# A change to a kernel

A Trainium2 kernel in Tile. Each change is traced through the code before it is run; then its result is given, and at the end why.

## The inputs

From the reference program:

~~~python
kernel_name = 'mk_conv_preact_d2_conv_nchw64_e1c7c7'
def setup_inputs(seed: int = 0):
    np.random.seed(seed)
    _w = jnp.asarray
    def _rec_inputs():
        import jax
        import jax.numpy as jnp
        _gk = jax.random.key(seed)
        x = -0.0006537 + 1.001 * jax.random.normal(jax.random.fold_in(_gk, 1), (4, 64, 96, 96), jnp.float32)
        return x
    x = _rec_inputs()
    def _L0_conv_setup():
        import jax, jax.numpy as jnp
        import numpy as np
        key = jax.random.key(seed)
        ks = jax.random.split(key, 10)
        B, C, H, W = (4, 64, 96, 96)
        C8 = C // 8
        R = C // 16
        s = 0.05
        return {'x': jax.random.normal(ks[0], (B, C, H, W), dtype=jnp.float32), 'wq': jax.random.normal(ks[1], (C8, C), dtype=jnp.float32) * s, 'bq': jnp.zeros((C8,), dtype=jnp.float32), 'wk': jax.random.normal(ks[2], (C8, C), dtype=jnp.float32) * s, 'bk': jnp.zeros((C8,), dtype=jnp.float32), 'wv': jax.random.normal(ks[3], (C, C), dtype=jnp.float32) * s, 'bv': jnp.zeros((C,), dtype=jnp.float32), 'ca_w1': jax.random.normal(ks[4], (R, C), dtype=jnp.float32) * s, 'ca_w2': jax.random.normal(ks[5], (C, R), dtype=jnp.float32) * s}
    _L0_conv_all = _L0_conv_setup()
    _L0_conv_in = {k: v for k, v in _L0_conv_all.items() if k in ('wq', 'bq', 'wk', 'bk', 'wv', 'bv', 'ca_w1', 'ca_w2', )}
    del _L0_conv_all
    def _L1_conv_setup():
        import jax, jax.numpy as jnp
        import numpy as np
        key = jax.random.key(seed)
        ks = jax.random.split(key, 5)
        B, C_in, C_out, H, W, k = (16, 64, 64, 256, 256, 16)
        scale = 1.0 / (C_in * C_out)
        return {'u': jax.random.normal(ks[0], (B, C_in, H, W), dtype=jnp.float32), 'W_pos_re': scale * jax.random.normal(ks[1], (C_in, C_out, k, k), dtype=jnp.float32), 'W_pos_im': scale * jax.random.normal(ks[2], (C_in, C_out, k, k), dtype=jnp.float32), 'W_neg_re': scale * jax.random.normal(ks[3], (C_in, C_out, k, k), dtype=jnp.float32), 'W_neg_im': scale * jax.random.normal(ks[4], (C_in, C_out, k, k), dtype=jnp.float32)}
    _L1_conv_all = _L1_conv_setup()
    _L1_conv_in = {k: v for k, v in _L1_conv_all.items() if k in ('W_pos_re', 'W_pos_im', 'W_neg_re', 'W_neg_im', )}
    del _L1_conv_all
    return {
        "x": x,
        "L0_conv_wq": _L0_conv_in["wq"],
        "L0_conv_bq": _L0_conv_in["bq"],
        "L0_conv_wk": _L0_conv_in["wk"],
        "L0_conv_bk": _L0_conv_in["bk"],
        "L0_conv_wv": _L0_conv_in["wv"],
        "L0_conv_bv": _L0_conv_in["bv"],
        "L0_conv_ca_w1": _L0_conv_in["ca_w1"],
        "L0_conv_ca_w2": _L0_conv_in["ca_w2"],
        "L1_conv_W_pos_re": _L1_conv_in["W_pos_re"],
        "L1_conv_W_pos_im": _L1_conv_in["W_pos_im"],
        "L1_conv_W_neg_re": _L1_conv_in["W_neg_re"],
        "L1_conv_W_neg_im": _L1_conv_in["W_neg_im"],
    }
~~~

## The kernel

This version passes the check below. Parts that the changes do not touch are left out, as marked.

~~~python
from contextlib import ExitStack
import concourse.bass as bass
import concourse.tile as tile
from concourse import mybir
from concourse._compat import with_exitstack
F32 = mybir.dt.float32
F32R = mybir.dt.float32r
AF = mybir.ActivationFunctionType
ALU = mybir.AluOpType
AX = mybir.AxisListType
PSUM = bass.MemoryType.PSUM
P = 128
B, C, H, W = 4, 64, 96, 96
N = H * W
HALF = N // 2
HIDDEN = B - 1
C8 = C // 8
R = C // 16
KW = 16
KH = 32
NB = 512
NBLK = HALF // NB
NKEY = 2 * NBLK
NCH = N // P
TILES = 2 * NCH
SIZE, HEAD = 7, 4
DIRECT = 12
AHEAD = 6 * SIZE
ALL = B * NBLK * TILES
ENGINES = {mybir.EngineType.PE, mybir.EngineType.Activation, mybir.EngineType.DVE}
LAG = 8
SIDE = 4
STRIP = 8 * W
SQ = 32
NSQ = H // SQ
NSTRIP = HALF // STRIP
ADDED = (4, 5)
APART, APART_LAST = 6, 4
GN_EPS = 1e-5
QK = 4 * C8
FIRST = {"wq": P, "wk": P, "wv": C + 2 * C8, "pav": P, "bq": 1, "bk": 1, "low": 2, "nhalf": 1,
         "bv": P, "bqk": 2 * C8}
SECOND = {"w1": R, "w2": P, "fw": 2 * KW, "fh": 4 * KH, "gh": 2 * H, "gw": 4 * W}
PLACE, _at = {}, 0
for _name, _n in {**FIRST, **SECOND}.items():
    PLACE[_name] = slice(_at, _at + _n)
    _at += _n
NCONST = _at
NFIRST = sum(FIRST.values())
NSLOT = 6
NEARLY = 12
NGROUP = 2
NPICK = 2
PICK = C + 4 * (NPICK - 1)
LATE = {"fw": NSQ * P, "fh": NGROUP * 2 * P, "pick": SIDE * PICK, "gh": 2 * P}
@with_exitstack
def tile_kernel(ctx: ExitStack, tc: tile.TileContext, x, cst, late, spec, out):
    nc = tc.nc
    xf = x.rearrange("b c (e h) w -> b e c (h w)", e=2)
    outf = out.rearrange("b c (e h) w -> b e c (h w)", e=2)
    def read(to, p, cols, queues):
        for e in range(2):
            queues[e].dma_start(to[bass.ts(e, C)], xf[p][e, :, cols])
    def write(p, cols, of, queues):
        for e in range(2):
            queues[e].dma_start(outf[p][e, :, cols], of[bass.ts(e, C)])
    const = ctx.enter_context(tc.tile_pool(name="const", bufs=1))
    xpool = ctx.enter_context(tc.tile_pool(name="xpool", bufs=1))
    small = ctx.enter_context(tc.tile_pool(name="small", bufs=2))
    dram = ctx.enter_context(tc.tile_pool(name="dram", bufs=1, space=bass.MemoryType.DRAM))
    cs = const.tile([P, NCONST], F32, tag="cs", name="cs")
    xs = []
    for p in range(B):
        xt = xpool.tile([P, HALF], F32, tag=f"x{p}", name=f"x{p}")
        step = NB if p == 0 else 3 * NB
        for s in range(HALF // step):
            cols = bass.ts(s, step)
            read(xt[:, cols], p, cols, (nc.sync, nc.scalar if p == 0 else nc.sync))
        if p == 0:
            nc.sync.dma_start(cs[:, :NFIRST], cst[:, :NFIRST])
        xs.append(xt)
    nc.sync.dma_start(cs[:, NFIRST:], cst[:, NFIRST:])
    vTs = [xpool.tile([P, NCH, C], F32, tag=f"vT{i}", name=f"vT{i}") for i in range(2)]
    def named(name, rows=P):
        return cs[:rows, PLACE[name]]
    pav, nhalf, low_sb = named("pav"), named("nhalf"), named("low")
    turn, moved = [0], [None, None]
    def evacuate(dst, src):
        turn[0] ^= 1
        if turn[0]:
            moved[0] = nc.vector.tensor_copy(dst, src)
        else:
            moved[1] = nc.scalar.copy(dst, src)
    def group_stats(stats, bank, name):
        mv = small.tile([P, 2], F32, tag=f"mv_{name}", name=f"mv_{name}", bufs=1)
        mr = small.tile([P, 2], F32, tag=f"mr_{name}", name=f"mr_{name}", bufs=1)
        t = small.tile([P, 1], F32, tag=f"t_{name}", name=f"t_{name}", bufs=1)
        d = small.tile([P, 1], F32, tag=f"d_{name}", name=f"d_{name}", bufs=1)
        def first():
            nc.vector.bn_aggr(mv, stats.rearrange("p s k -> p (s k)"))
        def second():
            shared()
            offset()
            spread_out()
        pm = []
        def shared():
            pm.append(bank(f"pm_{name}"))
            nc.tensor.matmul(pm[0][:, 0:1], pav, mv[:, 0:1], start=True, stop=True)
        def offset():
            nc.vector.tensor_copy(mr[:, 0:1], pm[0][:, 0:1])
            nc.vector.tensor_tensor(d, mv[:, 0:1], mr[:, 0:1], ALU.subtract)
        def spread_out():
            nc.vector.scalar_tensor_tensor(t, d, d, mv[:, 1:2], ALU.mult, ALU.add)
        def third():
            pv = bank(f"pv_{name}")
            nc.tensor.matmul(pv[:, 0:1], pav, t, start=True, stop=True)
            ve = small.tile([P, 1], F32, tag="ve", name=f"ve_{name}")
            nc.vector.tensor_scalar(ve, pv[:, 0:1], GN_EPS, None, ALU.add)
            nc.gpsimd.tensor_tensor(mr[:, 1:2], ve, nhalf, ALU.pow)
        if stats is None:
            return mr, [shared, offset, spread_out, third], mv
        return mr, [first, second, third], mv
    def normalize(dst, src, mr):
        nc.vector.tensor_scalar(dst, src, mr[:, 0:1], mr[:, 1:2], ALU.subtract, ALU.mult)
    def combine(p, s, gate, old):
        cols = bass.ts(s, STRIP)
        nc.vector.scalar_tensor_tensor(xs[p][:, cols], xs[p][:, cols], gate, old,
                                       ALU.mult, ALU.add)
    class Mixing:
        def __init__(self, n, bank, move):
            self.n, self.bank, self.move = n, bank, move
            self.u = KH * KW * 2 * n
            self.upad = 32 - SIDE * 2 * n
            self.vd = dram.tile([KH, SIDE * 2 * n, KW * C], F32, tag=f"vd{n}", name=f"vd_{n}")
        def spectrum(self):
            return self.ut[:, :self.u].rearrange("q (h k n s b) -> q n k h s b", h=KH, n=SIDE,
                                                 s=2, b=self.n)
        def constant_mode(self, b, rs):
            for part in range(2):
                rows = bass.ts(part, C)
                at = self.ut[rows, self.n * part + b:self.n * part + b + 1]
                nc.vector.tensor_tensor(at, at, rs[rows], ALU.add)
        def mix(self, q, half):
            pv = self.bank(f"pv_{self.n}_{q}_{half}")
            for k in range(2):
# ... lines 146 to 155 left out
            self.move(vm[:, :, bass.ts(half, 2 * C)], pv.rearrange("q (n m) -> q n m", n=SIDE))
        def keep(self, q, queue):
            for g in range(4):
                queue.dma_start(self.vd[4 * q + g],
                                self.vms[q][32 * g:32 * g + SIDE * 2 * self.n, :])
        def back(self, vt, to, first, rows, b, slot, n, parts, queue):
            M = KW // SIDE * C
            of = self.vd[first, (2 * n + slot) * self.n + b, n * M:(n + 1) * M]
            of = bass.AP(tensor=of.tensor, offset=of.offset,
                         ap=[[SIDE * 2 * self.n * KW * C, rows],
                             [2 * self.n * KW * C + M, parts], [1, M]])
            queue.dma_start(
                vt[to + first:to + first + rows, :parts * M].rearrange("h (n m) -> h n m", n=parts), of)
    class Hidden(Mixing):
        def __init__(self, bank, move, work):
            super().__init__(HIDDEN, bank, move)
            self.work = work
            self.rs, self.olds, self.xts = {}, {}, {}
            self.stats = [small.tile([P, 2 * NSTRIP, 6], F32, tag=f"stats1_{p}", bufs=1,
                                     name=f"stats1_{p}") for p in range(HIDDEN)]
            self.x1d = [dram.tile([P, HALF], F32, tag=f"x1_{p}", name=f"x1d_{p}")
                        for p in range(HIDDEN)]
            self.xd = dram.tile([NSTRIP, P, STRIP], F32, tag="xd", name="xd")
            self.ad = dram.tile([H, 2 * KW, C], F32, tag="ad", name="ad")
            self.zd = dram.tile([H, 2 * KW, HIDDEN, C], F32, tag="zd", name="zd")
        def fetch(self, p, s):
            self.olds[p, s] = self.work.tile([P, STRIP], F32, tag="old", bufs=2,
                                             name=f"old_{p}_{s}")
            read(self.olds[p, s], p, bass.ts(s, STRIP), (nc.sync, nc.sync))
        def result(self, p, s, gate):
            cols, old = bass.ts(s, STRIP), self.olds[p, s]
            if s + 1 < NSTRIP:
                self.fetch(p, s + 1)
            combine(p, s, gate, old)
            nc.sync.dma_start(self.x1d[p][:, cols], xs[p][:, cols])
            nc.vector.transpose(old, xs[p][:, cols])
            nc.sync.dma_start(self.xd[s], old)
            for i in (2 * s, 2 * s + 1):
                nc.vector.bn_stats(self.stats[p][:, i, :], xs[p][:, bass.ts(i, STRIP // 2)])
        def turned(self, p, s):
            self.xts[s] = self.work.tile([W, STRIP // W * P], F32, tag="xT", bufs=2,
                                         name=f"xT_{p}_{s}")
            for n in range(NSQ):
                nc.sync.dma_start(
                    self.xts[s][bass.ts(n, SQ), :].rearrange("w (h k c) -> w h k c", k=4, c=SQ),
                    self.xd[s].rearrange("(k w) (h n c) -> n w h k c", k=4, n=NSQ, c=SQ)[n])
        def stats_steps(self, p):
            mr, steps, _ = group_stats(self.stats[p], self.bank, f"l1_{p}")
            return steps + [lambda: self.spread(p, mr)]
        def spread(self, p, mr):
            rs = self.rs[p] = small.tile([P, 3], F32, tag="rs", name=f"rs_{p}")
            nc.vector.tensor_copy(rs[:, 0:1], mr[:, 1:2])
            nc.vector.tensor_scalar(rs[:, 1:2], mr[:, 1:2], -1.0, None, ALU.mult)
            nc.vector.tensor_scalar(rs[:, 2:3], mr[:, 0:1], mr[:, 1:2], float(-H),
                                    ALU.mult, ALU.mult)
        def along_w(self, p, m):
            pa = self.bank(f"pa_{p}_{m}")
            for g in range(4):
                nc.tensor.matmul(pa[bass.ts(g, 2 * KW), :], named("fw", W),
                                 self.xts[2 * m + g // 2][:, bass.ts(g % 2, NB)],
                                 start=True, stop=True)
            ae = self.work.tile([P, NB], F32, tag="ae", bufs=2, name=f"ae_{p}_{m}")
            self.move(ae, pa)
            if m == 0:
                self.ah = self.work.tile([P, 2 * KW * C], F32, tag="ah", name=f"ah_{p}")
# ... lines 221 to 226 left out
        def along_h(self, p):
# ... lines 228 to 240 left out
            t = self.work.tile([P, NB], F32, tag="ae", bufs=2, name=f"t_{p}")
# ... lines 242 to 248 left out
        def weights(self, rows):
            for h in rows:
                nc.sync.dma_start(self.wts[h], spec[h])
        def mixing(self, q, half):
            self.mix(q, half)
            if half == 0:
# ... lines 255 to 265 left out
        def back_h(self, e, half):
# ... lines 267 to 270 left out
                nc.tensor.matmul(pz[:H, i, :], named("gh")[rows, bass.ts(e, H)], vt[rows, :],
                                 start=True, stop=True)
            for i in range(2):
# ... lines 274 to 276 left out
                zt = self.work.tile([P, NB], F32, tag="ae", bufs=2, name=f"zt_{b}_{first}")
                self.move(zt[:H, :], pz[:H, i, :])
                nc.sync.dma_start(self.zd[:, ks, b, :],
                                  zt[:H, :].rearrange("h (k o) -> h k o", o=C))
            bs, first, n = ((slice(0, 2), e * KW + half * (KW // 2), KW // 2) if half < 2
                            else (slice(2, 3), e * KW, KW))
            for j in range(4):
                nc.sync.dma_start(
                    self.z[32 * j + first:32 * j + first + n, :, bs, :],
                    self.zd[j::4, first:first + n, bs, :].rearrange("h k b o -> k h b o"))
        def back_w(self, p, s):
            cols = bass.ts(s, STRIP)
            old = self.work.tile([P, STRIP], F32, tag="old", bufs=2, name=f"x1_{p}_{s}")
            nc.sync.dma_start(old, self.x1d[p][:, cols])
            py = self.banks(2)
            for i in range(2):
                for r in range(2):
                    rows, at = bass.ts(r, C), bass.ts(r, 2 * W)
                    for e in range(2):
                        nc.tensor.matmul(py[bass.ts(e, C), r, bass.ts(i, 2 * W)],
                                         self.z[rows, H // 8 * e + 2 * s + i, p, :],
                                         named("gw")[rows, at], start=True, stop=True)
            o = old.rearrange("p (i r m) -> p i r m", i=2, r=2)
            nc.vector.tensor_tensor(
                o, py[:, :, :4 * W].rearrange("p r (i m) -> p i r m", i=2), o, ALU.add)
            write(p, cols, old, (nc.sync, nc.sync))
    with tc.tile_pool(name="work", bufs=1) as work, \
            tc.tile_pool(name="kv", bufs=1) as kvp, \
            tc.tile_pool(name="q", bufs=2) as qp, \
            tc.tile_pool(name="att", bufs=1) as attp, \
            tc.tile_pool(name="ps_s", bufs=1, space=PSUM) as ps_s:
        banks = ps_s.tile([P, 8, NB], F32, tag="banks", name="banks")
        spare = [0]
        at = attp.tile([P, 14, NB], F32, tag="at", name="at")
        kT = kvp.tile([P, NKEY, 2, P], F32R, tag="kT", name="kT")
        split = [dram.tile([NBLK, QK, 3, NB], F32, tag=f"qk{p}", name=f"qk_{p}") for p in range(B)]
        NSTAGE = 8
        stage = work.tile([P, NSTAGE, NB // 2], F32, tag="stage", name="stage")
        def bank_a(name):
            return banks[:, spare[0], :]
        projected = [None]
        attended = [None]
        mark = [None]
        def low_or_high(dst, u, h, is_low):
            mark[0] = nc.vector.scalar_tensor_tensor(dst, h.bitcast(F32), is_low, u,
                                                     ALU.mult, ALU.add)
        def key_matmuls(p, s, side=0):
            pp = bank_a(f"pk_{p}_{s}")[:, bass.ts(side, NB // 2)]
            projected[0] = nc.tensor.matmul(pp, named("wk"), xs[p][:, bass.ts(s, NB // 2)],
                                            start=True, stop=True)
            return pp
        def key_splits(p, s, pp, ahead=False):
            shape = [P, NB // 2]
            u = qp.tile(shape, F32, tag="turned", name=f"full_k_{p}_{s}")
            h = qp.tile(shape, F32R, tag="t", name=f"high_k_{p}_{s}", bufs=1)
            if ahead:
                both(u, h, pp, named("bk"))
            else:
                nc.vector.tensor_scalar(u, pp, named("bk"), None, ALU.add)
                nc.vector.tensor_copy(h, u)
            low_or_high(kT[:, s, :, :], u.rearrange("p (m h) -> p h m", h=2),
                        h.rearrange("p (m h) -> p h m", h=2), low_sb[:, 1:2])
        def both(u, h, pp, bias):
            nc.scalar.activation(u, pp, AF.Identity, bias=bias)
            nc.vector.tensor_copy(h, u)
        def keys(p, s):
            key_splits(p, s, key_matmuls(p, s))
        def values_of(p, s, width=C + 2 * C8):
# ... lines 345 to 355 left out
            def values():
                for b in range(2):
                    nc.vector.tensor_tensor(
                        vTs[p % 2][:, 8 * s:8 * s + 8, :].rearrange(
                            "p (a h b) m -> p b a h m", h=2, b=2)[:, b],
                        pp[:, b, :, :C].rearrange("p (a h) m -> p a h m", h=2),
                        named("bv")[:, :C].unsqueeze(1).unsqueeze(1).to_broadcast([P, 2, 2, C]),
                        ALU.add)
            if width == C:
                return values
            u = qp.tile([P, 2, 4, 2 * C8], F32, tag="u", name=f"u_{p}_{s}")
# ... lines 367 to 372 left out
            def rest():
                t = qp.tile([P, 3, 2, 2, QK], F32R, tag="t", name=f"t_{p}_{s}", bufs=1)
# ... lines 375 to 384 left out
                turned = qp.tile([P, 3, 2, NB // 8], F32, tag="turned", name=f"turned_{p}_{s}")
# ... lines 386 to 393 left out
        def known_keys(p, s):
            come = stage[:, s % NSTAGE, :]
            for r in range(4):
                nc.gpsimd.dma_start(come[bass.ts(r, QK), :],
                                    split[p][s // 2][:, r // 2, bass.ts(s % 2, NB // 2)])
            return lambda: nc.vector.tensor_copy(
                kT[:, s, :, :], come.rearrange("p (m h) -> p h m", h=2))
        def queries(p, n):
            q = qp.tile([P, NB], F32R, tag="q", name=f"q_{p}_{n}")
            for i in range(8):
                nc.sync.dma_start(
                    q[bass.ts(i, QK // 2), :].bitcast(F32),
                    split[p][n][bass.ts(i // 2 % 2, QK // 2), 2, :])
            return q
        def first_queries():
            pq = bank_a("pq_first")
            projected[0] = nc.tensor.matmul(pq, named("wq"), xs[0][:, :NB], start=True, stop=True)
            q = qp.tile([P, NB], F32R, tag="q", name="q_first")
            def splits():
                qu, qh = at[:, 12, :], at[:, 13, :].bitcast(F32R)
                both(qu, qh, pq, named("bq"))
                low_or_high(q, qu, qh, low_sb[:, 0:1])
            return q, splits
        def energies(t):
            for i in range(total[t] - sizes[t], total[t]):
                r = 32 * (i % 4)
                nc.tensor.matmul(banks[:, bank_of(i), :],
                                 kT[r:r + 32, i % TILES // 8, i // 4 % 2, :],
                                 ask[i // TILES][r:r + 32, :], start=True, stop=True)
        def bank_of(i):
            return order[burst[i]][i - total[burst[i]] + sizes[burst[i]]]
        def parts(t):
            head = heads[t]
            for lo, part in ((0, order[t][:head]), (head, order[t][head:])):
                if part:
                    yield 7 * (t % 2) + lo, min(part), len(part)
        def place(i):
            of, bank, _ = next(p for p in parts(burst[i]) if p[1] <= bank_of(i) < p[1] + p[2])
            return of + bank_of(i) - bank
        def sigmoids(t):
            for of, bank, n in parts(t):
                nc.scalar.activation(at[:, of:of + n, :], banks[:, bank:bank + n, :], AF.Sigmoid)
        def values_times(t):
            h = done[t - 1] if t else 0
            while h < done[t]:
                n = 1 if h % 2 or h + 1 == done[t] else 2
                yield h // 2, slice(h % 2 * NB // 2, (h % 2 + n) * NB // 2)
                h += n
# ... lines 442 to 456 left out
        def stats_of(p):
            stats = small.tile([P, NBLK, 6], F32, tag=f"stats0_{p}", bufs=1, name=f"stats0_{p}")
            mr, steps, mv = group_stats(stats, bank_a, f"l0_{p}")
            each = [lambda s=s: nc.vector.bn_stats(stats[:, s, :], xs[p][:, bass.ts(s, NB)])
                    for s in range(NBLK)]
            norm = [lambda s=s: normalize(xs[p][:, bass.ts(s, NB)], xs[p][:, bass.ts(s, NB)], mr)
                    for s in range(NBLK)]
            return each + steps, norm, mv
        sums = [small.tile([P, NBLK], F32, tag=f"sums{p}", bufs=1, name=f"sums_{p}") for p in range(B)]
        maxs = [small.tile([P, NBLK], F32, tag=f"maxs{p}", bufs=1, name=f"maxs_{p}") for p in range(B)]
        def after(p):
            f = small.tile([P, 2], F32, tag=f"f{p}", bufs=1, name=f"f_{p}")
            top = small.tile([C, 1], F32, tag=f"top{p}", bufs=1, name=f"top_{p}")
            hid = small.tile([R, 2], F32, tag=f"hid{p}", bufs=1, name=f"hid_{p}")
            gate = small.tile([P, 1], F32, tag=f"gate{p}", bufs=1, name=f"gate_{p}")
            def means():
                tot = small.tile([P, 1], F32, tag="tot", name=f"tot_{p}")
                nc.vector.tensor_reduce(f[:, 1:2], maxs[p], AX.X, ALU.max)
                nc.vector.tensor_copy(top, f[C:, 1:2])
                nc.vector.tensor_reduce(tot, sums[p], AX.X, ALU.add)
                nc.vector.tensor_tensor(f[:C, 1:2], f[:C, 1:2], top, ALU.max)
                nc.vector.tensor_scalar(f[:, 0:1], tot, 1.0 / HALF, None, ALU.mult)
            def hidden():
                ph = bank_a(f"ph_{p}")
                nc.tensor.matmul(ph[:R, 1:2], named("w1", C), f[:C, 1:2], start=True, stop=True)
                nc.tensor.matmul(ph[:R, 0:1], named("w1"), f[:, 0:1], start=True, stop=True)
                nc.vector.tensor_scalar(hid[:, 0:1], ph[:R, 0:1], 0.5, 0.0, ALU.mult, ALU.max)
                nc.vector.tensor_scalar(hid[:, 1:2], ph[:R, 1:2], 0.0, None, ALU.max)
            def gates():
                pg = bank_a(f"pg_{p}")
                projected[0] = nc.tensor.matmul(pg[:, 0:2], named("w2", R), hid,
                                                start=True, stop=True)
                gsum = small.tile([P, 1], F32, tag="gsum", name=f"gsum_{p}")
                nc.vector.tensor_reduce(gsum, pg[:, 0:2], AX.X, ALU.add)
                nc.scalar.activation(gate, gsum, AF.Sigmoid)
            return gate, [means, hidden, gates], f
        def warm(s, n=NB // 2):
            nc.tensor.matmul(banks[:, 7, :n], xs[0][:, s * NB:s * NB + P], xs[0][:, s * NB:s * NB + n],
                             start=True, stop=True)
        table = small.tile([P, 1], F32, tag="t", name="table")
# ... lines 497 to 499 left out
        with tc.manual_schedule(engines=ENGINES):
# ... lines 501 to 514 left out
            first_keys = key_matmuls(0, 0)
            key_splits(0, 0, first_keys, True)
            spare[0] = 3
            q, split_queries = first_queries()
# ... lines 519 to 524 left out
            for s in (1, 2):
                key_splits(0, s, next_keys[s - 1], True)
        together, alone, ends = {}, {}, {}
        def end(t, step):
            ends.setdefault(t, []).append(step)
        def arrive(t, p, s):
            come = []
            end(t, lambda: come.append(known_keys(p, s)))
            end(t + (2 if p == 0 else 6), lambda: come[0]())
        again = []
        def bring(s):
            if s == 0:
                again.append(xpool.tile([P, HALF], F32, tag="vT0", name="again"))
            cols = bass.ts(s, STRIP)
            read(again[0][:, cols], B - 1, cols, (nc.sync, nc.sync))
        chain, ready, started = [], [0], [0]
        def follow(own, step, wait=1, since=0):
            chain.append((own, step, wait, since))
        early = []
        def fetch():
            held = xpool.tile([P, N], F32, tag="x0", name="w_early")
            early.extend(held[:, bass.ts(i, KW * C)] for i in range(9))
            for i, w in enumerate(early):
                nc.gpsimd.dma_start(w, spec[NSLOT + i])
        l1 = Hidden(bank_a, lambda dst, src: nc.vector.tensor_copy(dst, src), work)
        l1.banks = lambda n: banks[:, spare[0]:spare[0] + n, :]
        places = {}
        def home(p):
            places[p] = xpool.tile([P, HALF], F32, tag=f"x{p}", name=f"ws{p}")
# ... lines 554 to 565 left out
        def fetch(p):
            held = xpool.tile([P, HALF], F32, tag=f"x{p}", name=f"w_early_{p}")
            for i in range(4):
                w = held[:, bass.ts(i, KW * C)]
                nc.gpsimd.dma_start(w, spec[NSLOT + len(early)])
                early.append(w)
        def second_layer(p, first):
# ... lines 573 to 591 left out
            def room():
                vt = work.tile([P, 2 * KW * C], F32, tag="ah", name="vt_hidden")
                l1.vt, l1.vt2 = vt[:, :KW * C], vt[:, KW * C:][:, :KW // 2 * C]
# ... lines 595 to 611 left out
        def bank_order(few, odd, n):
            if way < 0:
                odd = not odd
            if few:
                a = [4, 5, 6, 3, 2, 1]
            elif n == HEAD:
                a = [4, 5, 6, 7, 3, 2, 1] if odd else [3, 4, 5, 6, 2, 1, 0]
            else:
                a = [5, 6, 7, 4, 3, 2, 1] if odd else [4, 5, 6, 3, 2, 1, 0]
                if way > 0 and n:
                    a[4:] = a[:3:-1]
            return a if way > 0 else [7 - bank for bank in a]
# ... lines 624 to 697 left out
        T = len(sizes)
        burst = [t for t, size in enumerate(sizes) for _ in range(size)]
        assert not chain and renewed == asked == B * NBLK, (chain, renewed, asked)
        with tc.manual_schedule(engines=ENGINES):
# ... lines 702 to 705 left out
            for t in range(T):
# ... lines 707 to 711 left out
                items = list(values_times(t))
                old = sum(1 for pair, _ in items if t and 2 * pair < total[t - 1])
                attend(items[:old])
                if t + 1 < T:
                    sigmoids(t + 1)
                at_work = next((i for i in range(old, len(items)) if sum(
                    c.stop - c.start for _, c in items[:i]) >= heads[min(t + 1, T - 1)] * NB // 2), len(items))
                attend(items[old:at_work])
                i, put_by = 0, []
                for size, step in together.get(t, ()):
# ... lines 722 to 729 left out
                    for step in put_off:
                        step()
                    put_off = []
        spare[0] = 7
        gate, steps, f = after(B - 1)
        with tc.issue_after(attended[0].ins):
            for n in (NB, NB // 2):
                nc.tensor.matmul(banks[:, 3, :n], cs[:, :P], cs[:, :n], start=True, stop=True)
        for step in steps:
            step()
    with tc.tile_pool(name="tail", bufs=1, reuse_waits="tile") as tail, \
            ExitStack() as banks:
        def psum(name, bufs=1):
            return banks.enter_context(
                tc.tile_pool(name=name, bufs=bufs, space=PSUM, reuse_waits="tile"))
        def place_of(tag, name):
            return tail.tile([P, KW * C], F32, tag=tag, name=name)
        def weight(h, to, queue):
            wts[h] = to
            queue.dma_start(to, spec[h])
        p, again = B - 1, again[0]
        x1 = xs[p]
        wts = {NSLOT + i: w for i, w in enumerate(early)}
        for h in range(NSLOT - 4):
            weight(h, place_of(f"w{h}", f"w_{h}"), nc.gpsimd)
        lc = tail.tile([P, sum(LATE.values())], F32, tag="late", name="lc")
        nc.gpsimd.dma_start(lc, late)
        w_mid = tail.tile([P, 4 * KW * C], F32, tag="z", name="w_mid")
        for i in range(4):
            weight(NSLOT - 4 + i, w_mid[:, bass.ts(i, KW * C)], nc.gpsimd)
        parts, at = {}, 0
        for name, n in LATE.items():
            parts[name] = lc[:, at:at + n]
            at += n
        fh = parts["fh"].rearrange("q (n s m) -> q n s m", n=NGROUP, s=2)
        picks = parts["pick"].rearrange("q (n m) -> q n m", n=SIDE)
        gh = parts["gh"].rearrange("q (e m) -> q e m", e=2)
        late_rows = iter(range(NSLOT + NEARLY, KH))
        last_v = xpool.tile([P, HALF], F32, tag=f"vT{p % 2}", name="w_late")
        for i in range(4):
            weight(next(late_rows), last_v[:, bass.ts(i, KW * C)], nc.sync)
        def occupy(n, behind, pd, cols=NB):
            with tc.issue_after(behind.ins):
                for _ in range(n):
                    nc.tensor.matmul(pd[:, :cols], cs[:, :P], cs[:, :cols], start=True, stop=True)
        small_bank = psum("ps_m")
        bank_m = lambda name: small_bank.tile([P, NB], F32, tag="m", name=name)
        l1 = Mixing(1, bank_m, evacuate)
        l1.wts = wts
        idle = small_bank.tile([P, NB], F32, tag="idle", name="idle")
        occupy(3, projected[0], idle)
        mr, steps, mv = group_stats(None, bank_m, "l1_last")
        less = small.tile([P, 1], F32, tag="less", name="less")
        squares = small.tile([P, NSTRIP], F32, tag="squares", name="squares")
        pa_bank, pu_bank = psum("ps_w", 2), psum("ps_u")
        pu = pu_bank.tile([P, NB], F32, tag="u", name="pu_last")
        along_w, along_h = [], []
        for n in range(NGROUP):
            along_w.append(pa_bank.tile([P, 2 * NB], F32, tag="a", name=f"pa_{n}"))
            with tc.issue_after(projected[0].ins):
                nc.tensor.matmul(along_w[n][:, 3 * NB // 2:], cs[:, :P], cs[:, :NB // 2],
                                 start=True, stop=True)
        for s in ADDED:
            cols = bass.ts(s, STRIP)
            nc.scalar.activation(x1[:, cols], x1[:, cols], AF.Copy, scale=gate)
            nc.gpsimd.dma_start(x1[:, cols], again[:, cols], accum_op=ALU.add)
        def strip(s):
            cols = bass.ts(s, STRIP)
            xt = place_of(f"t{s % 4}", f"xt_{s}")[:, :STRIP]
            nc.vector.transpose(xt, x1[:, cols])
            if s == 0:
                nc.vector.scalar_tensor_tensor(mv[:, 0:1], f[:, 0:1], gate, stats0[p][2][:, 0:1],
                                               ALU.mult, ALU.add)
                nc.vector.tensor_scalar(less, mv[:, 0:1], -1.0, None, ALU.mult)
            nc.scalar.activation(again[:, cols], x1[:, cols], AF.Square, bias=less,
                                 accum_out=squares[:, s:s + 1])
            n, i = divmod(s, NSTRIP // NGROUP)
            v = xt.rearrange("q (h n c) -> q n h c", n=NSQ, c=SQ)
            for k in range(NSQ):
                nc.tensor.matmul(along_w[n][:, bass.ts(i, STRIP // NSQ)],
                                 parts["fw"][:, bass.ts(k, P)], v[:, k],
                                 start=(k == 0), stop=(k == NSQ - 1))
        def rows_turned(n):
            a = place_of(f"a{n}", f"a_{n}")
            nc.vector.transpose(a, along_w[n].rearrange("q (h c) -> q c h", c=SQ))
            along_h.append(a.rearrange("q (c s k) -> q s c k", s=2, k=KW))
        def rows(n):
            for part in range(2):
                l1.last = nc.tensor.matmul(pu, fh[:, n, part], along_h[n][:, part],
                                           start=(n == 0 and part == 0),
                                           stop=(n == NGROUP - 1 and part == 1))
        l1.ut = tail.tile([P, l1.u + l1.upad], F32, tag="u", name="u_1")
        nc.gpsimd.memset(l1.ut[:, l1.u:], 0.0)
        u = l1.spectrum()[..., 0]
        lo, hi = slice(0, C), slice(C, P)
        t = place_of("s", "t")[:, :NB]
        turned = t.rearrange("q (n k h) -> q n k h", n=SIDE, h=KH)
        less_constant = small.tile([P, 1], F32, tag="const", name="less_constant")
        with tc.manual_schedule(engines=ENGINES):
            for s in range(NSTRIP):
                if s not in ADDED:
                    combine(p, s, gate, again[:, bass.ts(s, STRIP)])
                strip(s)
                if s in (1, 3):
                    steps[s // 2]()
            var = small.tile([P, 1], F32, tag="var", name="var")
            rows_turned(0)
            rows(0)
            nc.vector.tensor_reduce(var, squares, AX.X, ALU.add)
            nc.vector.tensor_scalar(mv[:, 1:2], var, 1.0 / HALF, None, ALU.mult)
            steps[2]()
            steps[3]()
            rows_turned(1)
            rows(1)
            nc.vector.tensor_scalar(less_constant, mr[:, 0:1], mr[:, 1:2], float(-H),
                                    ALU.mult, ALU.mult)
            nc.vector.transpose(t, pu.rearrange("q (c k) -> q k c", k=KW))
            for h in (slice(0, 8), slice(8, KH)):
                nc.scalar.activation(u[:, :, :, h, 0], turned[:, :, :, h], AF.Copy,
                                     scale=mr[:, 1:2])
                for to, of in ((lo, hi), (hi, lo)):
                    nc.vector.tensor_scalar(
                        u[to, :, :, h, 1], turned[of, :, :, h], mr[of, 1:2],
                        -1.0 if to == lo else 1.0, ALU.mult, ALU.mult)
                if h.start == 0:
                    l1.constant_mode(0, less_constant)
        occupy(2, l1.last, idle)
        for s in range(4):
            weight(next(late_rows), place_of(f"t{s}", f"w_t{s}"), nc.sync)
        for i in range(4):
            weight(next(late_rows), again[:, bass.ts(i, KW * C)], nc.sync)
        for n in range(NGROUP):
            weight(next(late_rows), place_of(f"a{n}", f"w_a{n}"), nc.sync)
        l1.vms = [tail.tile([P, KW * C], F32, tag="vm", bufs=4, name=f"vm_{q}")
                  for q in range(4)] + early[:4]
        banks.close()
        mix_bank = psum("ps_v", 1)
        l1.bank = lambda name: mix_bank.tile([P, NB], F32, tag="v", name=name, bufs=6)
        vt = place_of("w0", "vt")[:, :NB]
        last = KH // 4 - 1
        for q in range(KH // 4):
            l1.mix(q, 0)
            l1.mix(q, 1)
            if q <= last - NPICK:
                l1.keep(q, nc.sync)
            if q == 3:
                nc.gpsimd.memset(vt, 0.0)
            for first, rows_of, behind in ((0, 16, last - 1), (16, 16 - 4 * NPICK, last)):
                if q == behind:
                    with tc.issue_after(moved[1].ins):
                        for half in range(2):
                            for slot in range(2):
                                l1.back(vt, 64 * half + 32 * slot, first, rows_of, 0, slot,
                                        2 * half, 2, (nc.scalar, nc.sync)[slot])
        picked = mix_bank.tile([P, NB], F32, tag="picked", bufs=1, name="picked")
        M = KW // SIDE * C
        for n in range(2):
            for q in range(last - NPICK + 1, last + 1):
                for half in range(2):
                    at = 4 * (last - q)
                    l1.last = nc.tensor.matmul(
                        picked[bass.ts(half, C), bass.ts(n, M)],
                        picks[:, 2 * half + n, at:at + C], l1.vms[q][:, bass.ts(2 * half + n, M)],
                        start=(q == last - NPICK + 1), stop=(q == last))
        nc.vector.tensor_tensor(vt, picked, vt, ALU.add)
        occupy(1, l1.last, mix_bank.tile([P, NB], F32, tag="v", name="idle_v", bufs=6), NB // 2)
        banks.close()
        pz_bank, py_bank = psum("ps_z"), psum("ps_y", 2)
        pz = pz_bank.tile([P, 4, NB], F32, tag="z", name="pz_last")
        for i in range(2):
            for e in range(2):
                for half in range(2):
                    rows_of = bass.ts(half, 2 * KH)
                    moved[0] = nc.tensor.matmul(
                        pz[:, 2 * e + half, :].rearrange("q (k o) -> q k o", o=C)[
                            :, :, bass.ts(i, C // 2)],
                        gh[rows_of, e, :], vt[rows_of, :].rearrange("q (k o) -> q k o", o=C)[
                            :, :, bass.ts(i, C // 2)], start=True, stop=True)
        z = tail.tile([P, C, SQ], F32, tag="z", name="z_last")
        for i in range(4):
            cols = bass.ts(i, C // 4)
            nc.vector.transpose(z[:, cols, :],
                                pz.rearrange("q x (k o) -> q o (x k)", o=C)[:, cols, :])
        occupy(2, moved[0], py_bank.tile([P, 2, NB], F32, tag="y", name="idle_y")[:, 0])
        for s in range(NSTRIP):
            for part in ([0], [1]) if s == 0 else ([0, 1],):
                py = py_bank.tile([P, 2, NB], F32, tag="y", name=f"py_{s}_{part[0]}")
                for n, i in enumerate(part):
                    for r in range(2):
                        rows_of = bass.ts(r, C)
                        for e in range(2):
                            nc.tensor.matmul(
                                py[bass.ts(e, C), r, bass.ts(n, 2 * W)],
                                z[rows_of, :, H // 8 * e + 2 * s + i],
                                named("gw")[rows_of, bass.ts(r, 2 * W)], start=True, stop=True)
                n = len(part)
                cols = slice(s * STRIP + part[0] * STRIP // 2,
                             s * STRIP + (part[0] + n) * STRIP // 2)
                o = x1[:, cols].rearrange("q (i r m) -> q i r m", r=2, m=2 * W)
                nc.vector.tensor_tensor(
                    o, py[:, :, :2 * W * n].rearrange("q r (i m) -> q i r m", i=n), o, ALU.add)
                write(p, cols, x1[:, cols], (nc.sync, nc.scalar))
def _constants(l0):
    import numpy as np
    kh = np.r_[0:KH // 2, H - KH // 2:H]
    kw = np.arange(KW)
    tw = 2 * np.pi * ((np.arange(W)[:, None] * kw) % W) / W
    th = 2 * np.pi * ((np.arange(H)[:, None] * kh) % H) / H
    cw, sw, ch, sh = np.cos(tw), np.sin(tw), np.cos(th), np.sin(th)
    ortho = 1.0 / np.sqrt(H * W)
    twice = np.where(kw == 0, 1.0, 2.0)[:, None] * ortho
    row = np.arange(P)
    half = row // C
    a = np.zeros((P, NCONST), np.float32)
    def put(name, what, rows=slice(0, P)):
        a[rows, PLACE[name]] = what
    for name, w, bias in (("wq", "wq", "bq"), ("wk", "wk", "bk")):
        for col in range(P):
            b, o = (col // 32 % 2 if w == "wq" else col // C), col // 2 % C8
            a[b * C:(b + 1) * C, PLACE[name].start + col] = l0[w][o]
            a[col, PLACE[bias].start] = l0[bias][o]
    for b in range(2):
        rows = slice(b * C, (b + 1) * C)
        at = PLACE["wv"].start
        for i, w in enumerate(("wv", "wq", "wk")):
# ... lines 955 to 962 left out
    put("bv", np.tile(l0["bv"], 2)[None, :])
# ... lines 964 to 967 left out
    by_half = np.arange(H).reshape(2, H // 2).T.ravel()
    put("fh", np.concatenate([-ch, sh, ch, -sh], 1)[by_half], slice(0, H))
    gh = [np.concatenate([ch.T, -sh.T], 0), np.concatenate([sh.T, ch.T], 0)]
    put("gh", np.tile(np.concatenate(gh, 1), (2, 1)))
    put("gw", np.kron(np.eye(4), np.concatenate([twice * cw.T, -twice * sw.T], 0)))
    fw = np.concatenate([cw, -sw], 1) * ortho
    b = [np.kron(np.eye(4), fw[n * SQ:(n + 1) * SQ]) for n in range(NSQ)]
    lines = H // 2 // NGROUP
    for n in range(NGROUP):
        for c, s in ((ch, sh), (sh, -ch)):
            m = np.zeros((2, 2, SQ, 2, 2, KH))
            for e in range(2):
                of = e * (H // 2) + n * lines + np.arange(lines)
                for k in range(2):
                    m[e, k, :lines, 0, k], m[e, k, :lines, 1, k] = c[of], s[of]
            b.append(m.reshape(P, P))
    for n in range(SIDE):
        pick = np.zeros((P, PICK))
        for g in range(4):
            for slot in range(2):
                pick[32 * g + 2 * n + slot, 32 * slot + KH - 4 + g] = 1.0
        b.append(pick)
    fours = np.zeros((2 * KH, 2, 4, SQ))
    fours[..., :H // 4] = np.concatenate(gh, 1).reshape(2 * KH, 2, H // 4, 4).transpose(0, 1, 3, 2)
    b.append(np.tile(fours.reshape(2 * KH, 2 * P), (2, 1)))
    return a, np.concatenate(b, 1).astype(np.float32)
def kernel(**inputs):
    import numpy as np
    import concourse.bacc as bacc
    from concourse.bass_utils import run_bass_kernel_spmd
    given = {k: np.asarray(a) for k, a in inputs.items()}
    l0 = {k[len("L0_conv_"):]: a for k, a in given.items() if k.startswith("L0_conv_")}
    rows = [np.stack([given[f"L1_conv_W_{s}_re"], given[f"L1_conv_W_{s}_im"]])
            .transpose(3, 0, 1, 4, 2) for s in ("pos", "neg")]
    cst, late = _constants(l0)
    sent = {
        "x": given["x"],
        "cst": cst,
        "late": late,
        "spec": np.concatenate(rows).reshape(KH, P, KW * C),
    }
    nc = bacc.Bacc("TRN2", target_bir_lowering=False, num_devices=1)
    arrays, args = {}, []
    for name, a in sent.items():
        arrays[f"in_{name}_dram"] = np.ascontiguousarray(a)
        args.append(nc.dram_tensor(f"in_{name}_dram", a.shape, mybir.dt.from_np(a.dtype),
                                   kind="ExternalInput").ap())
    args.append(nc.dram_tensor("out_0_dram", (B, C, H, W), F32, kind="ExternalOutput").ap())
    with tile.TileContext(nc) as tc:
        tile_kernel(tc, *args)
    r = run_bass_kernel_spmd(nc, [arrays], core_ids=[0])
    return r.results[0]["out_0_dram"]
~~~

## The check

Each version is built for the chip and then run in the instruction-level simulator with its race detector on. The run must end, and the outputs must be finite and agree with the reference within bounds. A version can fail by a data race, a semaphore race, a deadlock, NaN or inf, wrong values, a read of memory that it has not written, or a refusal by the build. The simulator fills memory that was never written with NaN and refuses most reads of bytes that still belong to an earlier tile. Tile gives a tile its slot at its first write; tiles of one tag take their slots in the order in which the code first writes them, while other ready work may be reordered; a deadlock over slots is found when the kernel is built.

## Change 1, to the kernel above

~~~diff
--- before.py
+++ after.py
@@ -24,7 +24,7 @@
 NCH = N // P
 TILES = 2 * NCH
 SIZE, HEAD = 7, 4
-DIRECT = 12
+DIRECT = 8
 AHEAD = 6 * SIZE
 ALL = B * NBLK * TILES
 ENGINES = {mybir.EngineType.PE, mybir.EngineType.Activation, mybir.EngineType.DVE}
@@ -58,12 +58,10 @@
     nc = tc.nc
     xf = x.rearrange("b c (e h) w -> b e c (h w)", e=2)
     outf = out.rearrange("b c (e h) w -> b e c (h w)", e=2)
-    def read(to, p, cols, queues):
-        for e in range(2):
-            queues[e].dma_start(to[bass.ts(e, C)], xf[p][e, :, cols])
-    def write(p, cols, of, queues):
-        for e in range(2):
-            queues[e].dma_start(outf[p][e, :, cols], of[bass.ts(e, C)])
+    def read(to, p, cols, queue):
+        queue.dma_start(to, xf[p][:, :, cols])
+    def write(p, cols, of, queue):
+        queue.dma_start(outf[p][:, :, cols], of)
     const = ctx.enter_context(tc.tile_pool(name="const", bufs=1))
     xpool = ctx.enter_context(tc.tile_pool(name="xpool", bufs=1))
     small = ctx.enter_context(tc.tile_pool(name="small", bufs=2))
@@ -75,7 +73,7 @@
         step = NB if p == 0 else 3 * NB
         for s in range(HALF // step):
             cols = bass.ts(s, step)
-            read(xt[:, cols], p, cols, (nc.sync, nc.scalar if p == 0 else nc.sync))
+            read(xt[:, cols], p, cols, nc.sync)
         if p == 0:
             nc.sync.dma_start(cs[:, :NFIRST], cst[:, :NFIRST])
         xs.append(xt)
@@ -181,7 +179,7 @@
         def fetch(self, p, s):
             self.olds[p, s] = self.work.tile([P, STRIP], F32, tag="old", bufs=2,
                                              name=f"old_{p}_{s}")
-            read(self.olds[p, s], p, bass.ts(s, STRIP), (nc.sync, nc.sync))
+            read(self.olds[p, s], p, bass.ts(s, STRIP), nc.sync)
         def result(self, p, s, gate):
             cols, old = bass.ts(s, STRIP), self.olds[p, s]
             if s + 1 < NSTRIP:
@@ -299,7 +297,7 @@
             o = old.rearrange("p (i r m) -> p i r m", i=2, r=2)
             nc.vector.tensor_tensor(
                 o, py[:, :, :4 * W].rearrange("p r (i m) -> p i r m", i=2), o, ALU.add)
-            write(p, cols, old, (nc.sync, nc.sync))
+            write(p, cols, old, nc.sync)
     with tc.tile_pool(name="work", bufs=1) as work, \
             tc.tile_pool(name="kv", bufs=1) as kvp, \
             tc.tile_pool(name="q", bufs=2) as qp, \
@@ -536,7 +534,7 @@
             if s == 0:
                 again.append(xpool.tile([P, HALF], F32, tag="vT0", name="again"))
             cols = bass.ts(s, STRIP)
-            read(again[0][:, cols], B - 1, cols, (nc.sync, nc.sync))
+            read(again[0][:, cols], B - 1, cols, nc.sync)
         chain, ready, started = [], [0], [0]
         def follow(own, step, wait=1, since=0):
             chain.append((own, step, wait, since))
@@ -733,7 +731,7 @@
         spare[0] = 7
         gate, steps, f = after(B - 1)
         with tc.issue_after(attended[0].ins):
-            for n in (NB, NB // 2):
+            for n in (NB, NB, NB // 4):
                 nc.tensor.matmul(banks[:, 3, :n], cs[:, :P], cs[:, :n], start=True, stop=True)
         for step in steps:
             step()
@@ -777,7 +775,6 @@
         l1 = Mixing(1, bank_m, evacuate)
         l1.wts = wts
         idle = small_bank.tile([P, NB], F32, tag="idle", name="idle")
-        occupy(3, projected[0], idle)
         mr, steps, mv = group_stats(None, bank_m, "l1_last")
         less = small.tile([P, 1], F32, tag="less", name="less")
         squares = small.tile([P, NSTRIP], F32, tag="squares", name="squares")
@@ -787,8 +784,10 @@
         for n in range(NGROUP):
             along_w.append(pa_bank.tile([P, 2 * NB], F32, tag="a", name=f"pa_{n}"))
             with tc.issue_after(projected[0].ins):
-                nc.tensor.matmul(along_w[n][:, 3 * NB // 2:], cs[:, :P], cs[:, :NB // 2],
-                                 start=True, stop=True)
+                filled = nc.tensor.matmul(along_w[n][:, 3 * NB // 2:], cs[:, :P], cs[:, :NB // 2],
+                                          start=True, stop=True)
+        occupy(1, filled, idle)
+        occupy(1, filled, idle, NB // 2)
         for s in ADDED:
             cols = bass.ts(s, STRIP)
             nc.scalar.activation(x1[:, cols], x1[:, cols], AF.Copy, scale=gate)
@@ -838,8 +837,8 @@
             nc.vector.tensor_reduce(var, squares, AX.X, ALU.add)
             nc.vector.tensor_scalar(mv[:, 1:2], var, 1.0 / HALF, None, ALU.mult)
             steps[2]()
+            rows_turned(1)
             steps[3]()
-            rows_turned(1)
             rows(1)
             nc.vector.tensor_scalar(less_constant, mr[:, 0:1], mr[:, 1:2], float(-H),
                                     ALU.mult, ALU.mult)
@@ -874,13 +873,13 @@
                 l1.keep(q, nc.sync)
             if q == 3:
                 nc.gpsimd.memset(vt, 0.0)
-            for first, rows_of, behind in ((0, 16, last - 1), (16, 16 - 4 * NPICK, last)):
+            for first, rows_of, behind, queue in ((0, 16, last - 3, nc.gpsimd),
+                                                  (16, 16 - 4 * NPICK, last - 2, nc.sync)):
                 if q == behind:
-                    with tc.issue_after(moved[1].ins):
-                        for half in range(2):
-                            for slot in range(2):
-                                l1.back(vt, 64 * half + 32 * slot, first, rows_of, 0, slot,
-                                        2 * half, 2, (nc.scalar, nc.sync)[slot])
+                    for half in range(2):
+                        for slot in range(2):
+                            l1.back(vt, 64 * half + 32 * slot, first, rows_of, 0, slot,
+                                    2 * half, 2, queue)
         picked = mix_bank.tile([P, NB], F32, tag="picked", bufs=1, name="picked")
         M = KW // SIDE * C
         for n in range(2):
@@ -892,24 +891,23 @@
                         picks[:, 2 * half + n, at:at + C], l1.vms[q][:, bass.ts(2 * half + n, M)],
                         start=(q == last - NPICK + 1), stop=(q == last))
         nc.vector.tensor_tensor(vt, picked, vt, ALU.add)
-        occupy(1, l1.last, mix_bank.tile([P, NB], F32, tag="v", name="idle_v", bufs=6), NB // 2)
+        occupy(1, l1.last, mix_bank.tile([P, NB], F32, tag="v", name="idle_v", bufs=6))
         banks.close()
         pz_bank, py_bank = psum("ps_z"), psum("ps_y", 2)
-        pz = pz_bank.tile([P, 4, NB], F32, tag="z", name="pz_last")
+        z = tail.tile([P, C, SQ], F32, tag="z", name="z_last")
         for i in range(2):
+            pz = pz_bank.tile([P, 4, NB // 2], F32, tag=f"z{i}", name=f"pz_{i}")
             for e in range(2):
                 for half in range(2):
                     rows_of = bass.ts(half, 2 * KH)
                     moved[0] = nc.tensor.matmul(
-                        pz[:, 2 * e + half, :].rearrange("q (k o) -> q k o", o=C)[
-                            :, :, bass.ts(i, C // 2)],
-                        gh[rows_of, e, :], vt[rows_of, :].rearrange("q (k o) -> q k o", o=C)[
-                            :, :, bass.ts(i, C // 2)], start=True, stop=True)
-        z = tail.tile([P, C, SQ], F32, tag="z", name="z_last")
-        for i in range(4):
-            cols = bass.ts(i, C // 4)
-            nc.vector.transpose(z[:, cols, :],
-                                pz.rearrange("q x (k o) -> q o (x k)", o=C)[:, cols, :])
+                        pz[:, 2 * e + half, :], gh[rows_of, e, :],
+                        vt[rows_of, :].rearrange("q (k o) -> q k o", o=C)[:, :, bass.ts(i, C // 2)],
+                        start=True, stop=True)
+            for n in range(2):
+                cols = slice(i * C // 2 + n * C // 4, i * C // 2 + (n + 1) * C // 4)
+                nc.vector.transpose(z[:, cols, :], pz.rearrange(
+                    "q x (k o) -> q o (x k)", o=C // 2)[:, bass.ts(n, C // 4), :])
         occupy(2, moved[0], py_bank.tile([P, 2, NB], F32, tag="y", name="idle_y")[:, 0])
         for s in range(NSTRIP):
             for part in ([0], [1]) if s == 0 else ([0, 1],):
@@ -928,7 +926,7 @@
                 o = x1[:, cols].rearrange("q (i r m) -> q i r m", r=2, m=2 * W)
                 nc.vector.tensor_tensor(
                     o, py[:, :, :2 * W * n].rearrange("q r (i m) -> q i r m", i=n), o, ALU.add)
-                write(p, cols, x1[:, cols], (nc.sync, nc.scalar))
+                write(p, cols, x1[:, cols], (nc.sync, nc.scalar)[(s + part[0]) % 2])
 def _constants(l0):
     import numpy as np
     kh = np.r_[0:KH // 2, H - KH // 2:H]
~~~

### Trace

1. Hunks in order.
- `DIRECT` 12 to 8; no printed line uses it.
- `read`/`write`: one DMA over 128 partitions against DRAM `[2, 64, cols]`, instead of two of 64.
- Callers (`xt`, `fetch`, `back_w`, `bring`): a single queue.
- Filler matmuls on `banks[:, 3]`: widths 512, 512, 128.
- `occupy(3, projected[0], idle)` removed; two `occupy` calls behind `filled`.
- `rows_turned(1)` moves before `steps[3]()`.
- `l1.back` loads into `vt` move from q = 6, 7 to q = 4, 5; queues gpsimd and sync; `issue_after` removed.
- `idle_v` filler: 512 columns.
- `pz`: two tiles `[P, 4, 256]`, tags `z0`, `z1`; `z` declared earlier; transposes inside the loop.
- Last `write`: queue alternates.

2. `DIRECT`. The lines that use it are left out, so nothing is concluded from it.

3. Merged DMA. `xf[p][:, :, cols]` has order e, c, column, so partition e·64 + c receives the same row as `to[bass.ts(e, C)]` did. Counts for p = 0: 128 × 512 against 2 × 64 × 512, equal. The partition dim stays dim 0 on the SBUF side and the blocking is on the DRAM side. The Trainium skill, "DMA: Bandwidth & Descriptors", picks the engine count from both slowest dims, here 128 and 2, which gives 2 engines; that affects speed only. Descriptors: 64 rows per engine, at most 6144 bytes each, far under 65,535. The stores name each output element once. Whether the builder accepts a 2-D side against a 3-D side is not shown; this stays an open build risk.

4. Fillers. `banks[:, 3, :n]` with n = 512, 512, 128 stays inside one bank. `cs[:, :512]` is loaded by the two `cs` DMAs, which Tile tracks. `after(B - 1)` uses `spare[0] = 7`, another bank. `idle` is now first written after `filled`; it has its own tag and nobody reads it. The removed `occupy(3)` carried only a queue-order edge on PE. `idle_v` fills 512 columns of a `[P, NB]` tile, exactly one bank.

5. `rows_turned(1)` reads `along_w[1]`: columns 0–767 from strips 3–5 (`bass.ts(i, 256)`), columns 768–1023 from the `filled` matmul, all traced earlier. `steps[3]` is `third`: PE matmul of `t` into `pv`, DVE `ve`, GpSimd pow. DVE order becomes spread_out, transpose, `ve`; PE order stays `pv` matmul, `rows(1)`. Can these wait in a cycle? The `pv` matmul needs `t`, written before the transpose; `rows(1)` needs the transpose, which needs the strip matmuls and the `filled` matmul. Every edge points backwards in both queues.

6. Moved `back` calls. `last = 32 // 4 - 1 = 7`; `keep` runs for q ≤ 5 and writes `vd[4q .. 4q+3]`. First group: behind = 4, rows 0–15, written by `keep(0..3)`, all traced before. Second group: behind = 5, first = 16, 8 rows, 16–23, written by `keep(4)` and `keep(5)`. `keep(5)` stands above the `for first, ...` loop in the same trip, so it is traced before the read. `memset(vt, 0.0)` at q = 3 precedes both groups.
Destinations: `to` = 0, 32, 64, 96, plus rows 0–15 and 16–23, disjoint; rows 24–31 keep the memset zero. The ordering of `keep` before `back` is a tracked dependency on the DRAM tile `vd`; the removed `issue_after` gave only queue order on ACT, which never signalled DMA completion. The hand-built AP keeps `tensor=of.tensor`. The `vt` slot, tag `w0`, is taken at the memset as before, after the readers of `w_0`, whose lines in `mix` are left out. A plain fp32 copy on the gpsimd queue is legal.

7. New `pz` layout, space. Each tile holds 4 × 256 fp32 = 4096 bytes per partition, 2 banks. Two tags give 4 banks, and `ps_y` holds 2 × 2 banks: 8 in total, the same as before.

8. New `pz` layout, indices. The moving operand is `vt[rows_of]` as k = 8, o = 32 of 64, so 256 columns, matching `pz[:, x, :]`. The transpose view is o = 32, (x k) = 32; x steps 256 and k steps 32, 8 × 32 = 256, so the merge is regular. `cols` for (i, n): 0–15, 16–31, 32–47, 48–63, equal to channel 32i + 16n of the old layout. All four x are written before the transposes. `z` takes its slot at the first transpose, after `w_mid` (tag `z`) is released by mix matmuls already traced. The values agree if the writes land.

9. New `pz` layout, banks against row tiles. x = 2e + half sits at byte 1024·x:
- e = 0, half = 0: bytes 0–1023, bank 0, operands on partitions 0–63.
- e = 0, half = 1: bytes 1024–2047, bank 0, operands on partitions 64–127.
- e = 1, half = 0: bank 1, partitions 0–63.
- e = 1, half = 1: bank 1, partitions 64–127.
`rows_of = bass.ts(half, 2 * KH)` makes the two halves different row tiles, and `gh[rows_of, e, :]` has 128 columns, so both write all four quadrants. In the old layout x had 512 columns, so half 0 owned banks 0 and 2 and half 1 banks 1 and 3; `py[..., r, ...]` follows the same rule. Now two consecutive matmuls of different row tiles write one bank. The Trainium skill, "TensorE: Matmul & The Clock Gate", says such matmuls start a few nanoseconds apart and overlap. The Trainium skill, "PSUM — Partial Sum Buffer", says different row tiles may not access one bank at the same time, that software must synchronise them, and that this raises the collision error.

10. Does a line order the pair? The inner loop issues half 0 and half 1 back to back. Both read `vt` after the same DVE add, so both are ready together. Their columns are disjoint, and Tile gives two TensorE instructions queue order only, which does not cover row tiles. No `issue_after`, manual dependency or other engine's access lies between them. `start=True` clears only written-bits and nothing accumulates, so the flags are harmless. The unordered same-bank pair first occurs at i = 0, e = 0 and repeats four times in all.

11. Last `write`: (s + part[0]) % 2 gives sync, scalar for s = 0, then scalar, sync, and so on. Column ranges are disjoint and each follows its DVE add.

12. Weighing. The row-tile bank conflict of steps 9–10 is present on every schedule and rests on printed lines. A refusal of the merged DMA shapes would come earlier but is only possible, as is a build-time refusal of the bank sharing. The moved loads close on `keep(5)` preceding them. The forecast is a PSUM bank conflict between `pz[:, 0, :]` and `pz[:, 1, :]`.

Verdict before the run: it fails with a data race (chance of passing: 17 in 100).

### Result

The version failed with a data race.

~~~text
PsumBankConflict: PSUM bank conflict (core 0): PE WRITE(pz_0_16124) and the earlier PE WRITE(pz_0_16124) both use PSUM bank 0, partitions 0-31, and nothing orders them: the earlier instruction is PE instruction #12215 and engine PE is only synchronized with PE instructions through #12213. PSUM collision: two Tensor Engine matmuls from different row tiles (stationary operands at SBUF partitions 0 and 64, tiling mode 64x128) write the same PSUM bank quadrant (partitions 0-127 and 0-127) without ordering. The PE array runs different row tiles of one tiling mode concurrently; on trn2 this is NRT error 1004 (PSUM_COLLISION) at 4 or more fp32 columns per matmul and silently wrong sums at 1-2 columns.
Prior Instruction I-16125 :  PE Matmult wait:S[DVE_49]>=767 out=[dt.float32@pz_0_16124_set:[[1024, 128], [1, 256]]] in=[dt.float32@vt_15910_set:[[1024, 64], [64, 8], [1, 32]], dt.float32@lc_15762_set+1168:[[1424, 64], [1, 128]]] start_tensor_calc=True stop_tensor_calc=True tile_size=(64, 128) tile_position=(0, 0) 
Current Instruction I-16126 :  PE Matmult wait:S[DMASW0_49]>=576 out=[dt.float32@pz_0_16124_set+256:[[1024, 128], [1, 256]]] in=[dt.float32@vt_15910_set+65536:[[1024, 64], [64, 8], [1, 32]], dt.float32@lc_15762_set+92304:[[1424, 64], [1, 128]]] start_tensor_calc=True stop_tensor_calc=True tile_size=(64, 128) tile_position=(64, 0) 
~~~

## Trying a fix

Step 9 found this: I-16125 (rows 0, columns 0–255) and I-16126 (rows 64, offset 256) are half 0 and half 1 of `pz_0` in bank 0. Each half needs its own bank; two tiles of two banks suffice if `e` interleaves within it.

~~~diff
--- before.py
+++ after.py
@@ -897,10 +897,10 @@
         z = tail.tile([P, C, SQ], F32, tag="z", name="z_last")
         for i in range(2):
-            pz = pz_bank.tile([P, 4, NB // 2], F32, tag=f"z{i}", name=f"pz_{i}")
+            pz = pz_bank.tile([P, KW, 2, C // 2], F32, tag=f"z{i}", name=f"pz_{i}")
             for e in range(2):
                 for half in range(2):
                     rows_of = bass.ts(half, 2 * KH)
                     moved[0] = nc.tensor.matmul(
-                        pz[:, 2 * e + half, :], gh[rows_of, e, :],
+                        pz[:, bass.ts(half, KW // 2), e, :], gh[rows_of, e, :],
                         vt[rows_of, :].rearrange("q (k o) -> q k o", o=C)[:, :, bass.ts(i, C // 2)],
                         start=True, stop=True)
@@ -908,5 +908,5 @@
                 cols = slice(i * C // 2 + n * C // 4, i * C // 2 + (n + 1) * C // 4)
                 nc.vector.transpose(z[:, cols, :], pz.rearrange(
-                    "q x (k o) -> q o (x k)", o=C // 2)[:, bass.ts(n, C // 4), :])
+                    "q k e o -> q o e k")[:, bass.ts(n, C // 4), :, :])
         occupy(2, moved[0], py_bank.tile([P, 2, NB], F32, tag="y", name="idle_y")[:, 0])
         for s in range(NSTRIP):
~~~

Address 64k + 32e + o puts k = 0–7 (half 0) in bank 0 and k = 8–15 (half 1) in bank 1 of each tile. The total stays eight banks, and the transposes still read e, half, k in order, so `gw` rows match. The new risk is the transpose's four-dimensional input against a three-dimensional output; the kernel already transposes three dimensions into two. A later fault hidden by the stop is possible, so passing is likely, not certain. Chance of passing: 80 in 100.

The patched version passed the check.

The run confirms that one bank per `half` clears the conflict and that the four-dimensional transpose input builds and gives the right values; it was not run on a chip. The patch cures the fault and adds no ordering. The two `pz` tiles and the early transposes stay; given up are contiguous matmul outputs, now runs of 32 columns. `py` already has a bank per `r`, so no other printed place needs mending.

## Why change 1 failed

The rule is that of step 9, which the message states per bank quadrant: matmuls of different row tiles of one tiling mode may not write the same quadrant of one bank at once unless software orders them. The message shows that queue order on the TensorE is not such an order. Before the change each slice had `NB` = 512 fp32 columns, a whole 2 KiB bank, which kept the two halves apart. A chip would be harmed too: at 256 columns the message gives NRT error 1004 (not run on a chip).

The trace in hindsight. Steps 9 and 10 decided it and hold. One detail of step 4 is false: `NFIRST` is 613, so `cs[:, :512]` is loaded by the first `cs` DMA alone, not by two; its conclusion stands. The doubts of steps 3 and 12 are settled: the build accepted the merged DMA shapes and the bank sharing, and the patched version keeps the merged DMA, `DIRECT = 8`, the fillers and the moved `l1.back` loads. Step 2 rested on left-out uses of `DIRECT`, step 6 on the left-out lines of `mix` and on assumed tracking of the hand-built pattern on `vd`; the patched version's simulator pass supports both. The trace named no second fault, and the run showed none.

To carry over. When the layout of a PSUM tile changes, for example when its slices shrink below 512 fp32 columns, recompute the bank of each slice and check that matmuls of one tiling mode whose operands start at different partitions (different row tiles) do not write the same bank in the same 32-partition quadrant without an ordering between them.
